# A change to a kernel

A Trainium2 kernel in raw Bass. Each change is traced through the code before it is run; then its result is given, and at the end why.

## The inputs

From the reference program:

~~~python
kernel_name = 'mk_gnn_preln_d2_gnn_r8_a7d9f8'
~~~

The reference program's inputs, by name, type and shape:

~~~text
x: float32 [12500, 32]
src: int32 [400000]
dst: int32 [400000]
edge_attr_16: float32 [400000, 16]
edge_weight: float32 [400000]
L0_gnn_W_bond: float32 [16, 1024]
L0_gnn_b_bond: float32 [1024]
L0_gnn_W_ih: float32 [96, 32]
L0_gnn_W_hh: float32 [96, 32]
L0_gnn_b_ih: float32 [96]
L0_gnn_b_hh: float32 [96]
~~~

## The kernel

This version passes the check below. Parts that the changes do not touch are left out, as marked.

~~~python
from contextlib import ExitStack
import concourse.bass as bass
from concourse import mybir
F32 = mybir.dt.float32
BF16 = mybir.dt.bfloat16
I32 = mybir.dt.int32
ALU = mybir.AluOpType
ACT = mybir.ActivationFunctionType
AX = mybir.AxisListType
P = 128
STEPS = 4
CH = 4
NQ = 4
QP = P // NQ
CPT = QP // CH
J1 = 25
JG = 5
J2 = 16
J3 = P // CPT
GI = 4
GB = 7
BIG = 1 << 23
EPS = 1e-5
W_ONE, W_DST, W_WEIGHT, W_POS_D, W_LO_D, W3 = 16, 17, 18, 19, 20, 21
K1 = 17
def up(a, b):
    return -(-a // b) * b
class Chain:
    def __init__(self, engine, sem, base=0):
        self.engine, self.sem, self.base, self.n = engine, sem, base, 0
    def __call__(self, instruction):
        instruction.then_inc(self.sem, 1)
        self.n += 1
        self.engine.wait_ge(self.sem, self.base + self.n)
def pairs(engine, total, body):
    with engine.Fori(0, total // 2) as i:
        body(i * 2, 0, i)
        body(i * 2 + 1, 1, i)
    if total % 2:
        body(total - 1, 0, total // 2)
def pairs_after_first(engine, total, body):
    body(0, 0, 0, True)
    if total > 2:
        with engine.Fori(0, (total - 1) // 2) as i:
            body(i * 2 + 1, 1, i, False)
            body(i * 2 + 2, 0, i + 1, False)
    if total % 2 == 0:
        body(total - 1, 1, total // 2 - 1, False)
def gnn_program(nc, x, src, dst, attr, weight, w_bond, b_bond, w_ih, w_hh, b_ih, b_hh, out):
    N, D = x.shape
    E = src.shape[0]
    KA = attr.shape[1]
    assert D == 32 and KA == 16 and E % (P * J1) == 0
    HB = up(N, P) // P
    HG = up(HB, GB)
    NG = HG // GB
    T1 = E // P
    IT1 = T1 // J1
    T2 = up(T1 + HB, 2 * J2)
    IT2 = T2 // J2
    T3 = up(-(-(E + N * (CH - 1)) // P), 2 * GI * J3)
    IT3 = T3 // J3
    QS = T3 * QP
    QC = QS // CH
    NCH = NQ * QC
    FULL = N // P
    REST = N - FULL * P
    NT = J3 * CPT
    NGR = IT3 // GI
    GW = GI * NT
    assert T3 * P < BIG and T2 * P < BIG and HB <= P and HB * D <= 7 * 512 and NT == P and T2 % 4 == 0
    r3 = nc.dram_tensor("edges_by_node", [T3 * P, W3], F32).ap()
    m2_all = nc.dram_tensor("messages_by_bucket", [T2 * P + GI * P * J3, D + 1], F32).ap()
    m2 = m2_all[0:T2 * P]
    st = nc.dram_tensor("chunk_sums", [NCH, D], F32).ap()
    ht = nc.dram_tensor("h_table", [HG * P, D], F32).ap()
    gx = nc.dram_tensor("g_by_chunk", [NCH, D], F32).ap()
    gs = nc.dram_tensor("g_of_every_chunk", [NCH, D], F32).ap()
    flags = nc.dram_tensor("carry_flags", [NCH, 1], F32).ap()
    outer = ExitStack()
    with outer:
        def sem(name):
            return outer.enter_context(nc.semaphore(name))
        def alloc(stack):
            def sb(name, shape, dt=F32):
                return stack.enter_context(nc.sbuf_tensor(name, shape, dt))
            def pb(name, shape, dt=F32):
                return stack.enter_context(nc.psum_tensor(name, shape, dt))
            return sb, pb
        sb, _ = alloc(outer)
        iota_b = sb("iota_b", [P, P], BF16)
        iota1_b = sb("iota1_b", [P, P], BF16)
        iota1_f = sb("iota1_f", [P, P])
        part_f = sb("part_f", [P, 1])
        ident_f = sb("ident_f", [P, P])
        ident_b = sb("ident_b", [P, P], BF16)
        after_b = sb("after_b", [P, P], BF16)
        rest_b = sb("rest_b", [P, P], BF16)
        before_f = sb("before_f", [P, P])
        before_b = sb("before_b", [P, P], BF16)
        ones_f = sb("ones_f", [P, P])
        minus2 = sb("minus2", [P, 1])
        ones_b = sb("ones_b", [P, P], BF16)
        zrow = sb("zrow", [P, 1])
        pack_d = sb("pack_d", [1, T2 // 4], I32)
        node_s = sb("node_s", [P, P])
# ... lines 107 to 114 left out
        s_seen = sem("waits_seen")
        def hold(engine):
            engine.sem_inc(s_seen, 1)
        def hi_registers(eng, pack, word):
            w = eng.value_load(pack[0:1, bass.ds(word, 1)], min_val=0, max_val=(1 << 28) - 1)
            return [nc.s_assert_within((w // (1 << (7 * k))) % 128, 0, HB - 1,
                                       skip_runtime_bounds_check_because="buckets are numbered below HB")
                    for k in range(4)]
        with ExitStack() as sort:
# ... lines 124 to 129 left out
            def onehots(eng, out, key, width):
                n = out.shape[1]
                return eng.tensor_tensor(out, iota_b[:, 0:width].unsqueeze(1).broadcast_to([P, n, width]),
                                         key.unsqueeze(2).broadcast_to([P, n, width]), ALU.is_equal)
            def of(keys, it):
                return keys[:, bass.ds(it, 1), :].rearrange("p a u -> p (a u)")
            s_keys = sem("keys_loaded")
            s_iota = sem("iotas_made")
# ... lines 138 to 146 left out
            with ExitStack() as c1:
# ... lines 148 to 151 left out
                oh_d = [sb(f"oh_d{b}", [P, J1, P], BF16) for b in range(2)]
                dist = sb("distance", [P, J1, P], BF16)
                key_v = [sb(f"key_v{b}", [P, 3, J1], BF16) for b in range(2)]
                neg = [sb(f"neg_lo_d{b}", [P, J1]) for b in range(2)]
                key_i = sb("key_i", [P, IT1, J1], I32)
                tmp_i = sb("tmp_i", [P, IT1, J1], I32)
                zeros = sb("zeros", [P, 3200])
                one_fill = sb("one_fill", [P, NCH // P])
                iota_f = sb("iota_f", [P, P])
                iota_i = sb("iota_i", [P, P], I32)
                part_i = sb("part_i", [P, 1], I32)
                pnode_s = pb("pnode_s", [P, P])
                pnode_d = pb("pnode_d", [P, P])
                block = c1.enter_context(nc.Block())
                @block.sync
                def _(sp):
                    sp.dma_start(key_i[:], src.rearrange("(i p u) -> p i u", p=P, u=J1)).then_inc(s_keys, 16)
                    sp.wait_ge(s_split, 1)
                    sp.dma_start(key_i[:], dst.rearrange("(i p u) -> p i u", p=P, u=J1)).then_inc(s_keys, 16)
                    sp.wait_ge(s_zero, 1)
                    n = 0
                    for table in (r3, m2, gx):
                        flat = table.rearrange("(p a) w -> p (a w)", p=P)
                        for at in range(0, flat.shape[1], 3200):
                            m = min(3200, flat.shape[1] - at)
                            sp.dma_start(flat[:, at:at + m], zeros[:, 0:m]).then_inc(s_fill, 16)
                            n += 1
                    sp.dma_start(flags.rearrange("(p a) w -> p (a w)", p=P), one_fill[:]).then_inc(s_fill, 16)
                    sp.wait_ge(s_fill, 16 * (n + 1))
                @block.gpsimd
                def _(pool):
                    pool.iota(iota_i[:], [[1, P]], base=0, channel_multiplier=0).then_inc(s_iota, 1)
                    pool.iota(part_i[:], [[1, 1]], base=0, channel_multiplier=1).then_inc(s_iota, 1)
                    pool.memset(zeros[:], 0.0).then_inc(s_iota, 1)
                    pool.memset(one_fill[:], 1.0).then_inc(s_iota, 1)
                    pool.wait_ge(s_iota, 4)
                    pool.sem_inc(s_zero, 1)
                @block.vector
                def _(dve):
                    ch = Chain(dve, s_cv, steps_v[0])
                    dve.wait_ge(s_iota, 2)
                    ch(dve.tensor_copy(iota_f[:], iota_i[:]))
                    ch(dve.tensor_copy(iota_b[:], iota_i[:]))
                    ch(dve.tensor_copy(part_f[:], part_i[:]))
                    ch(dve.tensor_scalar(iota1_f[:], iota_f[:], 1.0, None, ALU.add))
                    ch(dve.tensor_scalar(ident_f[:], iota_f[:], part_f[:, 0:1], None, ALU.is_equal))
                    ch(dve.tensor_copy(ident_b[:], ident_f[:]))
                    ch(dve.tensor_scalar(before_f[:], iota_f[:], part_f[:, 0:1], None, ALU.is_gt))
                    ch(dve.tensor_copy(before_b[:], before_f[:]))
                    ch(dve.tensor_scalar(after_b[:], iota_f[:], part_f[:, 0:1], None, ALU.is_lt))
                    ch(dve.tensor_scalar(rest_b[:], iota_f[:], part_f[:, 0:1], None, ALU.is_le))
                    ch(dve.memset(ones_f[:], 1.0))
                    ch(dve.memset(minus2[:], -2.0))
                    ch(dve.memset(zrow[:], 0.0))
                    ch(dve.memset(oh_s[1][:, 0, :], 0.0))
                    dve.sem_inc(s_const, 1)
                    for keys in (lo_s, hi_s, lo_d, hi_d):
                        ch(dve.memset(keys[:, IT1], 0.0))
                    for n, (hi, lo) in enumerate(((hi_s, lo_s), (hi_d, lo_d))):
                        dve.wait_ge(s_keys, 16 * (n + 1))
                        ch(dve.tensor_scalar(tmp_i[:], key_i[:], 7, None, ALU.logical_shift_right))
                        ch(dve.tensor_copy(hi[:, 0:IT1], tmp_i[:]))
                        ch(dve.tensor_scalar(tmp_i[:], key_i[:], 127, None, ALU.bitwise_and))
                        ch(dve.tensor_copy(lo[:, 0:IT1], tmp_i[:]))
                        dve.sem_inc(s_split, 1)
                    base = steps_v[0] + ch.n
                    def build(it, b, i):
                        dve.wait_ge(s_cnt, it + 1)
                        st_ = Chain(dve, s_cv, it * 3 + base)
                        for k, key in enumerate((lo_s, hi_s, hi_d)):
                            st_(dve.tensor_copy(key_v[b][:, k, :], of(key, it)))
                        onehots(dve, oh_s[b][:], key_v[b][:, 0, :], P)
                        onehots(dve, oh_hs[b][:], key_v[b][:, 1, :], HB)
                        onehots(dve, oh_hd[b][:], key_v[b][:, 2, :], HB).then_inc(s_oh_v, 1)
                    pairs(dve, IT1, build)
                    ch.n += 3 * IT1
                    dve.wait_ge(s_cnt, IT1 + 2)
                    ch(dve.tensor_copy(node_s[:, 0:HB], pnode_s[:, 0:HB]))
                    ch(dve.tensor_copy(node_d[:, 0:HB], pnode_d[:, 0:HB]))
                    steps_v[0] += ch.n
                @block.scalar
                def _(act):
                    act.wait_ge(s_split, 2)
                    def build(it, b, i):
                        act.wait_ge(s_cnt, it + 1)
                        act.mul(neg[b][:], of(lo_d, it), -1.0).then_inc(s_neg, 1)
                        act.wait_ge(s_neg, it + 1)
                        act.wait_ge(s_oh_a, it)
                        for u in range(J1):
                            last = act.activation(dist[:, u, :], iota_b[:], ACT.Abs, bias=neg[b][:, u:u + 1], scale=1.0)
                        last.then_inc(s_dist, 1)
                        act.wait_ge(s_dist, it + 1)
                        act.activation(oh_d[b][:], dist[:], ACT.Relu, bias=ones_f[:, 0:1], scale=-1.0).then_inc(s_oh_a, 1)
                    pairs(act, IT1, build)
                @block.tensor
                def _(pe):
                    pe.wait_ge(s_const, 1)
                    for acc in (pnode_s, pnode_d):
                        clear = pe.matmul(acc[:], oh_s[1][:, 0, :], ident_b[:], start=True, stop=False, skip_group_check=True)
                    clear.then_inc(s_cnt, 2)
                    def count(it, b, i):
                        pe.wait_ge(s_oh_v, it + 1)
                        pe.wait_ge(s_oh_a, it + 1)
                        for u in range(J1):
                            pe.matmul(pnode_s[:, 0:HB], oh_s[b][:, u, :], oh_hs[b][:, u, :], start=False, stop=False, skip_group_check=True)
                            last = pe.matmul(pnode_d[:, 0:HB], oh_d[b][:, u, :], oh_hd[b][:, u, :], start=False, stop=False, skip_group_check=True)
                        last.then_inc(s_cnt, 1)
                    pairs(pe, IT1, count)
            sb, _ = alloc(sort)
# ... lines 261 to 264 left out
            s_pp = sem("sums_in_psum")
            with ExitStack() as c2:
                sb, pb = alloc(c2)
                tile_i = sb("tile_i", [P, T2], I32)
# ... lines 269 to 284 left out
                def _(pool):
                    pool.iota(tile_i[:], [[1, T2]], base=0, channel_multiplier=0).then_inc(s_io2, 1)
                    pool.iota(spare_i[:].rearrange("p j u -> p (j u)"), [[1, GI * J3]], base=T2 * P, channel_multiplier=GI * J3).then_inc(s_io2, 1)
                @block.vector
                def _(dve):
# ... lines 290 to 300 left out
                    ch(dve.tensor_tensor_scan(starts[:], one, t1[:], 0.0, ALU.mult, ALU.add))
                    ch(dve.tensor_tensor(starts[:], starts[:], t1[:], ALU.subtract))
                    product("transpose", ps[0:HB, 0:P], starts[:])
                    ch(dve.tensor_copy(tb[0:HB, :], ps[0:HB, 0:1]))
# ... lines 305 to 324 left out
                    ch(dve.tensor_tensor_scan(first[:], one, colsum[:], 0.0, ALU.mult, ALU.add))
                    ch(dve.tensor_tensor(first[:], first[:], colsum[:], ALU.subtract))
                    product(ps[:, 0:HB], before_f[:], nchunk[:])
                    ch(dve.tensor_tensor(first[:], first[:], ps[:, 0:HB], ALU.add))
# ... lines 329 to 347 left out
                def _(pe):
                    for n, job in enumerate(jobs):
                        pe.wait_ge(s_pv, n + 1)
                        if job[0] == "transpose":
                            pe.transpose(job[1], job[2], ident_f[:]).then_inc(s_pp, 1)
                        else:
                            pe.matmul(job[0], job[1], job[2], start=True, stop=True).then_inc(s_pp, 1)
            s_ld = [sem(f"edges_loaded{b}") for b in range(2)]
            s_row = sem("rows_made")
# ... lines 357 to 376 left out
            with ExitStack() as c3:
# ... lines 378 to 408 left out
                LS = QP.bit_length() - 1
                L3 = J3.bit_length() - 1
                L2 = J2.bit_length() - 1
                def ring(b, u):
                    return (b * J1 + u) % 2
                @block.sync
                def _(sp):
                    def load(it, b, i):
                        sp.wait_ge(s_row, it + 1)
                        e = bass.ds(it * (P * J1), P * J1)
                        sp.dma_start(at_[b][:], attr[e, :].rearrange("(p u) k -> p u k", p=P)).then_inc(s_ld[b], 16)
                        sp.dma_start(wt[b][:], weight[e].rearrange("(p u) -> p u", p=P)).then_inc(s_ld[b], 16)
                        sp.dma_start(di[b][:], dst[e].rearrange("(p u) -> p u", p=P)).then_inc(s_ld[b], 16)
                    pairs(sp, IT1, load)
                @block.tensor
                def _(pe):
                    pe.matmul(nextf[:, 0:HB], ident_f[:], slots[:], start=True, stop=False, skip_group_check=True)
                    pe.matmul(nextb[:, 0:HB], ident_f[:], starts[:], start=True, stop=False, skip_group_check=True).then_inc(s_init, 1)
                    def body(it, b, i):
                        def turn(u):
                            k = ring(b, u)
                            if u <= 1:
                                pe.wait_ge(s_ob, it * J1 + u + 1)
                            if u == 0:
                                hold(pe)
                                pe.transpose(ptp[k][0:2 * J1, 1, :], key_v[b][:].rearrange("p a u -> p (a u)"), ident_b[:])
                            pe.transpose(ptp[k][:, 0, :], o_lo[b][:, u, :], ident_b[:]).then_inc(s_tp, 1)
                        def rest(u):
                            pe.wait_ge(s_bxr, it * J1 + u + 1)
                            pe.matmul(nextb[:, 0:HB], rest_b[:], o_bd[b][:, u, :], start=False, stop=False, skip_group_check=True)
                        turn(0)
                        for u in range(J1):
                            t, k = it * J1 + u, ring(b, u)
                            if u:
                                rest(u - 1)
                            if u == 0:
                                pe.wait_ge(s_obd, t + 1)
                            pe.matmul(nextb[:, 0:HB], before_b[:], o_bd[b][:, u, :], start=False, stop=False,
                                      skip_group_check=True).then_inc(s_bx, 1)
                            if u + 1 < J1:
                                turn(u + 1)
                            pe.wait_ge(s_ev, t + 3)
                            pe.matmul(psame[k][:, 0:P], row_of[:, u, :], key_t[b][:], start=True, stop=True).then_inc(s_same, 1)
                            pe.wait_ge(s_nf, t + 1)
                            pe.matmul(nextf[:, 0:HB], o_lo[b][:, u, :], o_hi[b][:, u, :], start=False, stop=False,
                                      skip_group_check=True).then_inc(s_add, 1)
                            pe.matmul(plook[k][:, 0:HB], ot_f[k][:], nfs[k][:], start=True, stop=True).then_inc(s_look, 1)
                        rest(J1 - 1)
                    pe.sem_inc(s_look, 2)
                    pairs(pe, IT1, body)
                @block.scalar
                def _(act):
                    act.sem_inc(s_row, 2)
                    act.sem_inc(s_ev, 2)
                    act.wait_ge(s_init, 1)
                    def negate(it, b):
                        act.mul(negd[b][:], of(hi_d, it), -1.0).then_inc(s_nd, 1)
                    def build_bd(it, b, u):
                        t, k = it * J1 + u, ring(b, u)
                        if u == 0:
                            act.wait_ge(s_nd, it + 1)
                        act.activation(distd[k][:], iota_b[:, 0:HB], ACT.Abs, bias=negd[b][:, u:u + 1], scale=1.0).then_inc(s_dd, 1)
                        act.wait_ge(s_dd, t + 1)
                        act.activation(o_bd[b][:, u, :], distd[k][:], ACT.Relu, bias=ones_f[:, 0:1], scale=-1.0).then_inc(s_obd, 1)
                    negate(0, 0)
                    build_bd(0, 0, 0)
                    build_bd(0, 0, 1)
                    def body(it, b, i):
                        def copy(u):
                            t, k = it * J1 + u, ring(b, u)
                            act.wait_ge(s_tp, t + 1)
                            if u == 0:
                                act.copy(key_t[b][:], ptp[k][0:2 * J1, 1, :])
                            act.copy(ot_f[k][:], ptp[k][:, 0, :]).then_inc(s_ev, 1)
                        copy(0)
                        for u in range(J1):
                            t, k = it * J1 + u, ring(b, u)
                            act.wait_ge(s_add, t)
                            act.copy(nfs[k][:], nextf[:, 0:HB]).then_inc(s_nf, 1)
                            if u + 1 < J1:
                                copy(u + 1)
                            if u == J1 - 3:
                                negate(it + 1, 1 - b)
                            if u + 2 < J1:
                                build_bd(it, b, u + 2)
                            else:
                                build_bd(it + 1, 1 - b, u + 2 - J1)
                        act.wait_ge(s_ld[b], i * 48 + 48)
                        act.wait_ge(s_sc[b], i * (16 * J1))
                        act.copy(row[b][:, :, 0:KA], at_[b][:])
                        act.copy(row[b][:, :, W_WEIGHT], wt[b][:])
                        act.copy(row[b][:, :, W_DST].bitcast(I32), di[b][:])
                        act.add(row[b][:, :, W_LO_D], of(lo_d, it), 1.0).then_inc(s_row, 1)
                    pairs(act, IT1, body)
                @block.vector
                def _(dve):
                    KP = 18
                    AHEAD = 3
# ... lines 507 to 509 left out
                    for u in range(J1):
                        c0(dve.tensor_scalar(row_of[:, u, :], part_f[0:2 * J1, 0:1].broadcast_to([2 * J1, P]), float(u), float(P),
                                             ALU.is_equal, ALU.mult))
                        c0(dve.scalar_tensor_tensor(out=row_of[:, u, :], in0=part_f[0:2 * J1, 0:1].broadcast_to([2 * J1, P]),
                                                    scalar=float(u + J1), in1=row_of[:, u, :], op0=ALU.is_equal, op1=ALU.add))
                    base = c0.n
                    dve.sem_inc(s_lr, 2)
# ... lines 517 to 528 left out
                    def build(it, b, u):
                        dve.tensor_scalar(o_lo[b][:, u, :], iota_b[:], key_f[b][:, 0, u:u + 1], None, ALU.is_equal)
                        dve.tensor_scalar(o_hi[b][:, u, 0:HB], iota_b[:, 0:HB], key_f[b][:, 1, u:u + 1], None, ALU.is_equal).then_inc(s_ob, 1)
                    def place_r3_a(ch, b):
                        ch(dve.tensor_tensor(slot[:], look[b][:], rep_[b][:], ALU.add))
# ... lines 534 to 550 left out
                    def place_m2_a(ch, b):
                        ch(dve.tensor_copy(si[:], bpos[b][:]))
                        ch(dve.tensor_scalar(ti[:], si[:], 7, J2 - 1, ALU.logical_shift_right, ALU.bitwise_and))
                    def place_m2_b(ch, b):
                        pos = row[b][:, :, W_POS_D].bitcast(I32)
# ... lines 556 to 571 left out
                    def body(it, b, i, first):
                        ch = Chain(dve, s_v3, (it - 1) * KP + base) if not first else None
                        for u in range(J1):
# ... lines 575 to 579 left out
                            dve.scalar_tensor_tensor(out=psame[k][:, 0:P], in0=psame[k][:, 0:P], scalar=key_f[b][:, 2, u:u + 1],
                                                     in1=after_b[:], op0=ALU.is_equal, op1=ALU.mult,
                                                     accum_out=rep_[b][:, u:u + 1]).then_inc(s_rp, 1)
                            if u == J1 - AHEAD - 1:
# ... lines 584 to 601 left out
                def _(pool):
                    for h in range(HB):
                        pool.indirect_dma_start(
                            out=flags, out_offset=bass.IndirectOffsetOnAxis(ap=flag_at[:, h:h + 1], axis=0),
                            in_=zrow[:], in_offset=None, bounds_check=NCH - 1, oob_is_err=False).then_inc(s_flag, 16)
                    def scatter(it, b, i):
                        pool.wait_ge(s_row, it + 3)
                        pool.wait_ge(s_place, it + 3)
                        hold(pool)
                        for u in range(J1):
                            pool.indirect_dma_start(
                                out=r3, out_offset=bass.IndirectOffsetOnAxis(ap=place[b][:, u:u + 1], axis=0),
                                in_=row[b][:, u, :], in_offset=None).then_inc(s_sc[b], 16)
                    pairs(pool, IT1, scatter)
                    pool.wait_ge(s_sc[0], 16 * J1 * ((IT1 + 1) // 2))
                    pool.wait_ge(s_sc[1], 16 * J1 * (IT1 // 2))
                    pool.wait_ge(s_flag, 16 * HB)
        lay = ExitStack()
        with lay:
# ... lines 621 to 649 left out
            def node_rows(table, rows):
                return table[0:rows].rearrange("(h l) d -> l h d", l=P)
# ... lines 652 to 663 left out
                def _(sp):
                    sp.wait_ge(s_xz, 1)
                    n = 1
                    sp.dma_start(xs[:, 0:FULL, :], node_rows(x, FULL * P)).then_inc(s_x, 16)
                    if REST:
                        sp.dma_start(xs[0:REST, FULL, :], x[FULL * P:N, :]).then_inc(s_x, 16)
                        n = 2
                    sp.wait_ge(s_wz, 1)
                    for q in range(NQ):
                        rows = wl[q * D:(q + 1) * D]
                        sp.dma_start(rows[:, 0:KA, :], w_bond.rearrange("k (i j) -> i k j", j=D)).then_inc(s_w, 16)
                        sp.dma_start(rows[:, KA, :], b_bond.rearrange("(i j) -> i j", j=D)).then_inc(s_w, 16)
                    sp.dma_start(wg[0:D], w_ih.rearrange("(b g) j -> g b j", g=D)).then_inc(s_w, 16)
                    sp.dma_start(wg[D:2 * D], w_hh.rearrange("(b g) j -> g b j", g=D)).then_inc(s_w, 16)
                    sp.dma_start(wx[2 * D:2 * D + 1, 0:3 * D], b_ih.rearrange("(a g) -> a g", a=1)).then_inc(s_w, 16)
                    sp.dma_start(wx[2 * D + 1:2 * D + 2, 0:2 * D], b_hh[0:2 * D].rearrange("(a g) -> a g", a=1)).then_inc(s_w, 16)
                    sp.dma_start(wx[2 * D + 1:2 * D + 2, 3 * D:4 * D], b_hh[2 * D:3 * D].rearrange("(a g) -> a g", a=1)).then_inc(s_w, 16)
                    sp.wait_ge(s_xz, 2)
                    sp.dma_start(node_rows(ht, HG * P), cat[:, :, D:2 * D]).then_inc(s_h0, 16)
                    sp.wait_ge(s_h0, 16)
                @block.scalar
                def _(act):
                    act.wait_ge(s_sq, 1)
                    act.sqrt(var[:], var[:]).then_inc(s_sqd, 1)
                @block.vector
                def _(dve):
                    ch = Chain(dve, s_cv, steps_v[0])
                    ch(dve.memset(xs[:, FULL:HG, :], 0.0)) if FULL < HG else None
                    dve.sem_inc(s_xz, 1)
                    ch(dve.memset(wx[:], 0.0))
                    dve.sem_inc(s_wz, 1)
                    ch(dve.memset(wb[:], 0.0))
                    ch(dve.memset(cat[:], 1.0))
                    ch(dve.tensor_copy(pni[:], part_f[:]))
                    ch(dve.tensor_scalar(pni[:], pni[:], QP - 1, CH.bit_length() - 1, ALU.bitwise_and, ALU.logical_shift_right))
                    ch(dve.tensor_copy(pn[:], pni[:]))
                    ch(dve.tensor_scalar(mask4[:], iota1_f[:, 0:CPT], -1.0, pn[:, 0:1], ALU.add, ALU.is_equal))
                    dve.wait_ge(s_x, 16 * (2 if REST else 1))
                    norm_relu(dve, ch, xs[:], cat[:, :, D:2 * D], tmp[:])
                    dve.sem_inc(s_xz, 1)
                    dve.wait_ge(s_w, 16 * (2 * NQ + 5))
                    ch(dve.transpose(wlt[:].rearrange("p k j -> p (k j)"), wl[:].rearrange("p k j -> p (k j)")))
                    for q in range(NQ):
                        a = q * D
                        ch(dve.tensor_copy(wb[a:a + D, :, a:a + D], wlt[a:a + D]))
                    ch(dve.transpose(wgt[:].rearrange("p k j -> p (k j)"), wg[:].rearrange("p k j -> p (k j)")))
                    ch(dve.tensor_copy(wx[0:D, 0:3 * D], wgt[0:D].rearrange("p k j -> p (k j)")))
                    ch(dve.tensor_copy(wx[D:2 * D, 0:2 * D], wgt[D:2 * D, 0:2].rearrange("p k j -> p (k j)")))
                    ch(dve.tensor_copy(wx[D:2 * D, 3 * D:4 * D], wgt[D:2 * D, 2]))
                    steps_v[0] += ch.n
# ... lines 714 to 740 left out
            GPB = 2
            NB = J3 // GPB
            RING = 4
            KC = K1 * CPT
            with ExitStack() as c7:
# ... lines 746 to 768 left out
                def nsteps(eng, body):
                    with eng.Fori(0, STEPS) as s:
                        body(s)
# ... lines 772 to 778 left out
                def _(sp):
                    def step(s):
                        def group(n0, ng, b, i, g, past):
                            for j in range(GI):
                                sp.wait_ge(s_a, n0 + j + 1)
                                sp.wait_ge(s_hb, n0 + j + 1)
                                sp.dma_start(rec[j][:], rows3[bass.ds(g * GI + j, 1)].rearrange("a p w -> (a p) w")).then_inc(s_rec[j], 16)
                            sp.wait_ge(s_scan, ng + 1)
                            sp.dma_start(fl[b][:], flag_rows[bass.ds(g, 1)].rearrange("a q c -> (a q) c")
                                         .unsqueeze(1).broadcast_to([NQ, QP, GW])).then_inc(s_fl[b], 16)
                        groups_of_step(sp, s, group)
                        for b in range(2):
                            sp.wait_ge(s_st[b], s * (32 * NGR) + 32 * NGR)
                        for q in range(NQ - 1):
                            sp.dma_start(cr[:, q, :], st[QC * (q + 1) - 1:QC * (q + 1), :].broadcast_to([P, D])).then_inc(s_cr, 16)
                        for g in range(NG):
                            sp.wait_ge(s_new, s * NG + g + 1)
                            sp.dma_start(ht[g * GB * P:(g + 1) * GB * P].rearrange("(h l) d -> l h d", l=P),
                                         cat[:, g * GB:(g + 1) * GB, D:2 * D]).then_inc(s_hw, 16)
                        sp.wait_ge(s_hw, s * (16 * NG) + 16 * NG)
                        hold(sp)
                    nsteps(sp, step)
                @block.gpsimd
                def _(pool):
                    def step(s):
                        pool.wait_ge(s_hw, s * (16 * NG))
                        hold(pool)
                        def group(n0, ng, b, i, g, past):
                            for j in range(GI):
                                pool.wait_ge(s_rec[j], ng * 16 + 16)
                                pool.wait_ge(s_hb, n0 + j + 1)
                                hold(pool)
                                for u in range(J3):
                                    if u % (J3 // 2) == 0 and not (past == 0 and j < 2):
                                        pool.wait_ge(s_t, n0 * NB + (j * NB + NB + (NB // 2 if u else 0)))
                                        hold(pool)
                                    pool.indirect_dma_start(
                                        out=hb[j][:, u, :], out_offset=None, in_=ht,
                                        in_offset=bass.IndirectOffsetOnAxis(ap=rec[j][:, u, W_DST:W_DST + 1].bitcast(I32), axis=0)
                                    ).then_inc(s_hg[j], 16)
                        groups_of_step(pool, s, group)
                        for b in range(2):
                            pool.wait_ge(s_st[b], s * (32 * NGR) + 32 * NGR)
                        hold(pool)
                        for g in range(NG):
                            for h in range(g * GB, (g + 1) * GB):
                                pool.indirect_dma_start(
                                    out=sums[:, h, :], out_offset=None, in_=st,
                                    in_offset=bass.IndirectOffsetOnAxis(ap=last_chunk[:, h:h + 1], axis=0)).then_inc(s_g[g], 16)
                    nsteps(pool, step)
                @block.vector
                def _(dve):
                    K = 2 * (NQ - 1) * NG + 3 * NG
# ... lines 832 to 842 left out
                    def step(s):
# ... lines 844 to 873 left out
                        group(s * IT3 + GI, s * NGR + 1, 1, 0, 1, 1)
                        with dve.Fori(1, NGR // 2) as i:
                            make_a(s * IT3 + i * (2 * GI), s * NGR + i * 2, 0, 0)
                            group(s * IT3 + i * (2 * GI), s * NGR + i * 2, 0, i, i * 2, 2)
# ... lines 878 to 899 left out
                        def update(g):
# ... lines 901 to 905 left out
                            dve.wait_ge(s_tanh, s * NG + g + 1)
                            ch(dve.tensor_tensor(tw[:], h, tn[:], ALU.subtract))
                            ch(dve.tensor_tensor(tw[:], tw[:], rz[:, :, D:2 * D], ALU.mult))
                            dve.tensor_tensor(h, tw[:], tn[:], ALU.add).then_inc(s_new, 1)
                            dve.wait_ge(s_new, s * NG + g + 1)
                        aggregate(0)
                        for g in range(NG):
                            if g + 1 < NG:
                                aggregate(g + 1)
                            update(g)
                        assert ch.n == (2 * (NQ - 1)) * NG + 3 * NG == K, (ch.n, K)
                    nsteps(dve, step)
                @block.tensor
                def _(pe):
                    pe.sem_inc(s_t, 2 * NB)
                    pe.sem_inc(s_msg, 2)
                    pe.sem_inc(s_tr, 2)
                    def step(s):
                        def weigh(ng, b, copied, part):
                            if part == 0:
                                pe.wait_ge(s_ts, copied)
                                pe.wait_ge(s_scan, ng + 2)
                            for k in range(K1 * part // GI, K1 * (part + 1) // GI):
                                last = pe.matmul(pm[:, 0:GW], wb[:, k, :], ts[b][:, k, :], start=(k == 0), stop=(k == K1 - 1))
                            if part == GI - 1:
                                last.then_inc(s_msg, 1)
                        def turn_scan(ng, b):
                            pe.wait_ge(s_scan, ng + 3)
                            pe.wait_ge(s_sc, ng + 1)
                            hold(pe)
                            for t in range(GI):
                                last = pe.transpose(px[:, t, :], sc[b][:, t * NT:(t + 1) * NT], ident_f[:])
                            last.then_inc(s_tr, 1)
                        def group(n0, ng, b, i, g_, past):
                            for j in range(GI):
                                pe.wait_ge(s_a, n0 + (j + GI + 1))
                                pe.wait_ge(s_hb, n0 + (j + GI + 1))
                                for g in range(NB):
                                    if g == NB // 2 and past:
                                        weigh(ng - 1, 1 - b, n0 * NB + RING, j)
                                    if g == NB // 2 and j == 2 and past == 2:
                                        turn_scan(ng - 2, b)
                                    pe.wait_ge(s_ts, n0 * NB + (j * NB + g + 1))
                                    for u in range(g * GPB, (g + 1) * GPB):
                                        at = (u - g * GPB) * KC
                                        last = pe.matmul(pt[g % RING][:, at:at + KC], hq[j % 2][:, u, :, :].rearrange("p q d -> p (q d)"),
                                                         am[j % 2][:, u, :, :].rearrange("p k c -> p (k c)"), start=True, stop=True)
                                    last.then_inc(s_t, 1)
                        groups_of_step(pe, s, group)
                        turn_scan(s * NGR + NGR - 2, 0)
                        for part in range(GI):
                            weigh(s * NGR + NGR - 1, 1, s * (IT3 * NB) + IT3 * NB + RING, part)
                        turn_scan(s * NGR + NGR - 1, 1)
                        for g in range(NG):
                            pe.wait_ge(s_agg, s * NG + g + 1)
                            pe.wait_ge(s_ct, s * NG + g)
                            for h in range(GB):
                                last = pe.transpose(pt[h // 4][0:2 * D + 2, (h % 4) * P:(h % 4 + 1) * P],
                                                    cat[:, g * GB + h, :], ident_f[:])
                            last.then_inc(s_catt, 1)
                            pe.wait_ge(s_ct, s * NG + g + 1)
                            pe.wait_ge(s_pre, s * NG + g)
                            for h in range(GB):
                                last = pe.matmul(pg[:, h, :], ct[:, h, :], wx[:], start=True, stop=True)
                            last.then_inc(s_gate, 1)
                    nsteps(pe, step)
                @block.scalar
                def _(act):
                    act.sem_inc(s_ts, RING)
                    act.sem_inc(s_sc, 1)
                    def step(s):
                        def store(ng, b, uses, g_):
                            act.wait_ge(s_tr, ng + 3)
                            act.wait_ge(s_st[b], uses * (16 * GI))
                            act.copy(sct[b][:], px[:]).then_inc(s_sc, 1)
                            act.wait_ge(s_sc, ng + 2)
                            for t in range(GI):
                                act.dma_start(st_rows[bass.ds(g_ * GI + t, 1)].rearrange("a c q d -> (a c) q d"),
                                              sct[b][:, t, :].rearrange("c (q d) -> c q d", d=D)).then_inc(s_st[b], 16)
                        def group(n0, ng, b, i, g_, past):
                            act.wait_ge(s_msg, ng + 1)
                            for j in range(GI):
                                for g in range(NB):
                                    if j == 3 and g == 2 and past == 2:
                                        store(ng - 2, b, s * (NGR // 2) + i - 1, g_ - 2)
                                    act.wait_ge(s_t, n0 * NB + (j * NB + g + 1 + 2 * NB))
                                    w = GPB * CPT
                                    at = j * NT + g * w
                                    act.copy(ts[b][:, :, at:at + w].rearrange("p k (u c) -> p u k c", c=CPT),
                                             pt[g % RING][:, 0:GPB * KC].rearrange("p (u k c) -> p u k c", u=GPB, k=K1)
                                             ).then_inc(s_ts, 1)
                        groups_of_step(act, s, group)
                        store(s * NGR + NGR - 2, 0, s * (NGR // 2) + NGR // 2 - 1, NGR - 2)
                        store(s * NGR + NGR - 1, 1, s * (NGR // 2) + NGR // 2 - 1, NGR - 1)
                        for g in range(NG):
                            act.wait_ge(s_catt, s * NG + g + 1)
                            act.wait_ge(s_gate, s * NG + g)
                            act.copy(ct[:, 0:4, :], pt[0][0:2 * D + 2, :].rearrange("p (h l) -> p h l", l=P))
                            act.copy(ct[:, 4:GB, :], pt[1][0:2 * D + 2, 0:(GB - 4) * P].rearrange("p (h l) -> p h l", l=P)).then_inc(s_ct, 1)
                            act.wait_ge(s_gate, s * NG + g + 1)
                            act.wait_ge(s_new, s * NG + g)
                            act.activation(rz[:], pg[:, 0:GB, 0:2 * D], ACT.Sigmoid).then_inc(s_sig, 1)
                            act.wait_ge(s_pre, s * NG + g + 1)
                            act.activation(tn[:], tn[:], ACT.Tanh).then_inc(s_tanh, 1)
                    nsteps(act, step)
# ... lines 1011 to 1033 left out
            with ExitStack() as c8:
# ... lines 1035 to 1053 left out
                MP = 6
                def message_groups(eng, spread, rows):
                    spread(0, 0, 0)
                    with eng.Fori(0, NGR // 2 - 1) as i:
                        spread(i * 2 + 1, 1, i)
                        rows(i * 2, 0, i)
# ... lines 1060 to 1065 left out
                def _(sp):
                    sp.wait_ge(s_xz2, 1)
                    sp.dma_start(xs[:, 0:FULL, :], node_rows(x, FULL * P)).then_inc(s_x2, 16)
                    if REST:
                        sp.dma_start(xs[0:REST, FULL, :], x[FULL * P:N, :]).then_inc(s_x2, 16)
                    sp.wait_ge(s_gs, 16 * HB)
                    def spread(g, b, i):
                        sp.wait_ge(s_gt, g + 1)
                        for j in range(GI):
                            sp.dma_start(gl[b][:, j, :].rearrange("c (q d) -> c q d", d=D),
                                         gx_rows[bass.ds(g * GI + j, 1)].rearrange("a c q d -> (a c) q d")).then_inc(s_gl[b], 16)
                        sp.wait_ge(s_gsc, g + 1)
                        sp.dma_start(fl[b][:], flag_rows[bass.ds(g, 1)].rearrange("a q c -> (a q) c")
                                     .unsqueeze(1).broadcast_to([NQ, QP, GW])).then_inc(s_fl2[b], 16)
                    def rows(g, b, i):
                        for j in range(GI):
                            sp.wait_ge(s_mm, (g * GI + j) * MP + MP)
                            sp.dma_start(rec[j][:], rows3[bass.ds(g * GI + j, 1)].rearrange("a p w -> (a p) w")).then_inc(s_rl[j], 16)
                            if j == 0:
                                sp.wait_ge(s_gst[b], i * (16 * GI) + 16 * GI)
                            sp.dma_start(ge[j][:].rearrange("p u d -> p (u d)"),
                                         gs_chunks[bass.ds(g * GI + j, 1)].rearrange("a k w -> (a k) w")
                                         .unsqueeze(1).broadcast_to([NQ * CPT, CH, J3 * D])).then_inc(s_ge[j], 16)
                    message_groups(sp, spread, rows)
# ... lines 1090 to 1148 left out
                def _(act):
                    for n in (2, 3):
                        act.wait_ge(s_sq, n)
                        act.sqrt(var[:], var[:]).then_inc(s_sqd, 1)
                    act.sem_inc(s_gc, 1)
                    def spread(g, b, i):
                        act.wait_ge(s_gtb, g + 3)
                        act.wait_ge(s_gst[b], i * (16 * GI))
                        act.copy(gc[b][:], pgb[:]).then_inc(s_gc, 1)
                        act.wait_ge(s_gc, g + 2)
                        for t in range(GI):
                            act.dma_start(gs_rows[bass.ds(g * GI + t, 1)].rearrange("a k q d -> (a k) q d"),
                                          gc[b][:, t, :].rearrange("c (q d) -> c q d", d=D)).then_inc(s_gst[b], 16)
                    message_groups(act, spread, lambda g, b, i: None)
                    for b in range(2):
                        act.wait_ge(s_gst[b], 16 * GI * (NGR // 2))
                @block.tensor
                def _(pe):
                    pe.wait_ge(s_sv, 1)
                    pe.matmul(pgb[:, 0, 0:1], sv[:].rearrange("p q d -> p (q d)"), ones_f[:, 0:1], start=True, stop=True).then_inc(s_ini, 1)
                    pe.sem_inc(s_gt, 2)
                    pe.sem_inc(s_gtb, 2)
                    def spread(g, b, i):
                        pe.wait_ge(s_gl[b], i * (16 * GI) + 16 * GI)
                        pe.wait_ge(s_gsc, g + 2)
                        hold(pe)
                        for j in range(GI):
                            last = pe.transpose(pgt[:, j * NT:(j + 1) * NT], gl[b][:, j, :], ident_f[:])
                        last.then_inc(s_gt, 1)
                        pe.wait_ge(s_gpm, g + 1)
                        pe.wait_ge(s_gc, g + 1)
                        hold(pe)
                        for j in range(GI):
                            last = pe.transpose(pgb[:, j, :], gpm[:, j, :], ident_f[:])
                        last.then_inc(s_gtb, 1)
                    message_groups(pe, spread, lambda g, b, i: None)
                @block.gpsimd
                def _(pool):
                    pool.wait_ge(s_g7, 1)
                    for h in range(HB):
                        pool.indirect_dma_start(
                            out=gx, out_offset=bass.IndirectOffsetOnAxis(ap=flag_at[:, h:h + 1], axis=0),
                            in_=sums[:, h, :], in_offset=None, bounds_check=NCH - 1, oob_is_err=False).then_inc(s_gs, 16)
                    def rows(g, b, i):
                        for j in range(GI):
                            pool.wait_ge(s_mm, (g * GI + j) * MP + (MP * GI + MP))
                            hold(pool)
                            for u in range(J3):
                                pool.indirect_dma_start(
                                    out=m2_all, out_offset=bass.IndirectOffsetOnAxis(ap=ix[j][:, u:u + 1], axis=0),
                                    in_=ms[j][:, u, :], in_offset=None).then_inc(s_ms[j], 16)
                    message_groups(pool, lambda g, b, i: None, rows)
                    for j in range(GI):
                        pool.wait_ge(s_ms[j], 16 * J3 * NGR)
            s_ldn = [sem(f"messages_loaded{b}") for b in range(2)]
            s_on = sem("onehots_n")
            s_sum = sem("messages_summed")
            s_acc0 = sem("sums_cleared")
            s_z8 = sem("zeros_8")
            s_y = sem("y_made")
            s_out = sem("out_stored")
            rows8 = m2.rearrange("(i p u) w -> i p (u w)", p=P, u=J2)
            with ExitStack() as c9:
                sb, pb = alloc(c9)
                mr = [sb(f"mr{b}", [P, J2, D + 1]) for b in range(2)]
                on = [sb(f"on{b}", [P, J2, P]) for b in range(2)]
                zero = sb("zero8", [P, 512])
                y = sb("y", [P, HB, D])
                acc = pb("node_sums", [P, 7 * 512])
                block = c9.enter_context(nc.Block())
                G = J2 // 4
                @block.sync
                def _(sp):
                    def load(it, b, i):
                        sp.wait_ge(s_sum, it + 1)
                        sp.dma_start(mr[b][:], rows8[bass.ds(it, 1)].rearrange("a p w -> (a p) w")).then_inc(s_ldn[b], 16)
                    pairs(sp, IT2, load)
                    sp.wait_ge(s_y, 1)
                    n = 0
                    if FULL:
                        sp.dma_start(node_rows(out, FULL * P), y[:, 0:FULL, :]).then_inc(s_out, 16)
                        n += 16
                    if REST:
                        sp.dma_start(out[FULL * P:N, :], y[0:REST, FULL, :]).then_inc(s_out, 16)
                        n += 16
                    sp.wait_ge(s_out, n)
                @block.vector
                def _(dve):
                    dve.memset(zero[:], 0.0).then_inc(s_z8, 1)
                    def build(it, b, i):
                        dve.wait_ge(s_ldn[b], i * 16 + 16)
                        dve.wait_ge(s_sum, it + 1)
                        for u in range(J2):
                            last = dve.tensor_scalar(on[b][:, u, :], iota1_f[:], mr[b][:, u, D:D + 1], None, ALU.is_equal)
                        last.then_inc(s_on, 1)
                    pairs(dve, IT2, build)
                    dve.wait_ge(s_sum, IT2 + 2)
                    ch = Chain(dve, s_cv, steps_v[0])
                    ch(dve.tensor_tensor(y[:], acc[:, 0:HB * D].rearrange("p (h d) -> p h d", d=D),
                                         dis[:, 0:HB].unsqueeze(2).broadcast_to([P, HB, D]), ALU.mult))
                    dve.tensor_tensor(y[:], y[:], xs[:, 0:HB, :], ALU.add).then_inc(s_y, 1)
                @block.tensor
                def _(pe):
                    pe.sem_inc(s_sum, 2)
                    pe.wait_ge(s_z8, 1)
                    for k in range(7):
                        pe.matmul(acc[:, 512 * k:512 * k + 512], zero[:, 0:P], zero[:], start=True, stop=False, skip_group_check=True)
                    def body(it, b, i):
                        regs = [hi_registers(pe, pack_d, it * G + g) for g in range(G)]
                        pe.wait_ge(s_on, it + 1)
                        for u in range(J2):
                            last = pe.matmul(acc[:, bass.ds(regs[u // 4][u % 4] * D, D)], on[b][:, u, :], mr[b][:, u, 0:D],
                                             start=False, stop=False, skip_group_check=True)
                        last.then_inc(s_sum, 1)
                    pairs(pe, IT2, body)
_INS = ["x", "src", "dst", "edge_attr_16", "edge_weight", "L0_gnn_W_bond", "L0_gnn_b_bond", "L0_gnn_W_ih",
        "L0_gnn_W_hh", "L0_gnn_b_ih", "L0_gnn_b_hh"]
def kernel(**inputs):
    import numpy as _np
    import concourse.bacc as _bacc
    from concourse import mybir as _mybir
    from concourse.bass_utils import run_bass_kernel_spmd as _run
    nc = _bacc.Bacc("TRN2", target_bir_lowering=False, num_devices=1)
    arrays, args = {}, []
    for name in _INS:
        a = _np.ascontiguousarray(inputs[name])
        arrays[f"in_{name}_dram"] = a
        args.append(nc.dram_tensor(f"in_{name}_dram", a.shape, _mybir.dt.from_np(a.dtype), kind="ExternalInput").ap())
    shape = inputs["x"].shape
    args.append(nc.dram_tensor("out_0_dram", shape, _mybir.dt.float32, kind="ExternalOutput").ap())
    gnn_program(nc, *args)
    r = _run(nc, [arrays], core_ids=[0])
    return r.results[0]["out_0_dram"]
~~~

## The check

Each version is built for the chip and then run in the instruction-level simulator with its race detector on. The run must end, and the outputs must be finite and agree with the reference within bounds. A version can fail by a data race, a semaphore race, a deadlock, NaN or inf, wrong values, a read of memory that it has not written, or a refusal by the build. The simulator fills memory that was never written with NaN and refuses most reads of bytes that still belong to an earlier tile.

## Change 1, to the kernel above

~~~diff
--- before.py
+++ after.py
@@ -58,6 +58,7 @@
     IT1 = T1 // J1
     T2 = up(T1 + HB, 2 * J2)
     IT2 = T2 // J2
+    assert IT2 % 2 == 0
     T3 = up(-(-(E + N * (CH - 1)) // P), 2 * GI * J3)
     IT3 = T3 // J3
     QS = T3 * QP
@@ -1202,6 +1203,10 @@
                         pool.wait_ge(s_ms[j], 16 * J3 * NGR)
             s_ldn = [sem(f"messages_loaded{b}") for b in range(2)]
             s_on = sem("onehots_n")
+            s_p1 = sem("first_parts")
+            s_r1 = sem("first_rests")
+            s_p2 = sem("second_parts")
+            s_p3 = sem("third_parts")
             s_sum = sem("messages_summed")
             s_acc0 = sem("sums_cleared")
             s_z8 = sem("zeros_8")
@@ -1211,7 +1216,9 @@
             with ExitStack() as c9:
                 sb, pb = alloc(c9)
                 mr = [sb(f"mr{b}", [P, J2, D + 1]) for b in range(2)]
-                on = [sb(f"on{b}", [P, J2, P]) for b in range(2)]
+                on = [sb(f"on{b}", [P, J2, P], BF16) for b in range(2)]
+                parts = [sb(f"message_parts{b}", [P, 3, J2, D], BF16) for b in range(2)]
+                rest = [sb(f"message_rest{b}", [P, J2, D]) for b in range(2)]
                 zero = sb("zero8", [P, 512])
                 y = sb("y", [P, HB, D])
                 acc = pb("node_sums", [P, 7 * 512])
@@ -1237,16 +1244,38 @@
                     dve.memset(zero[:], 0.0).then_inc(s_z8, 1)
                     def build(it, b, i):
                         dve.wait_ge(s_ldn[b], i * 16 + 16)
+                        dve.wait_ge(s_p1, it + 1)
+                        dve.tensor_tensor(rest[b][:], mr[b][:, :, 0:D], parts[b][:, 0], ALU.subtract).then_inc(s_r1, 1)
                         dve.wait_ge(s_sum, it + 1)
                         for u in range(J2):
-                            last = dve.tensor_scalar(on[b][:, u, :], iota1_f[:], mr[b][:, u, D:D + 1], None, ALU.is_equal)
+                            last = dve.tensor_scalar(on[b][:, u, :], iota1_b[:], mr[b][:, u, D:D + 1], None, ALU.is_equal)
                         last.then_inc(s_on, 1)
+                        dve.wait_ge(s_p2, it + 1)
+                        dve.tensor_tensor(parts[b][:, 2], rest[b][:], parts[b][:, 1], ALU.subtract).then_inc(s_p3, 1)
                     pairs(dve, IT2, build)
                     dve.wait_ge(s_sum, IT2 + 2)
                     ch = Chain(dve, s_cv, steps_v[0])
                     ch(dve.tensor_tensor(y[:], acc[:, 0:HB * D].rearrange("p (h d) -> p h d", d=D),
                                          dis[:, 0:HB].unsqueeze(2).broadcast_to([P, HB, D]), ALU.mult))
                     dve.tensor_tensor(y[:], y[:], xs[:, 0:HB, :], ALU.add).then_inc(s_y, 1)
+                @block.scalar
+                def _(act):
+                    def first_part(it, b, i):
+                        act.wait_ge(s_ldn[b], i * 16 + 16)
+                        act.wait_ge(s_sum, it + 1)
+                        act.copy(parts[b][:, 0], mr[b][:, :, 0:D]).then_inc(s_p1, 1)
+                    def second_part(it, b):
+                        act.wait_ge(s_r1, it + 1)
+                        act.copy(parts[b][:, 1], rest[b][:]).then_inc(s_p2, 1)
+                    first_part(0, 0, 0)
+                    with act.Fori(0, IT2 // 2 - 1) as i:
+                        second_part(i * 2, 0)
+                        first_part(i * 2 + 1, 1, i)
+                        second_part(i * 2 + 1, 1)
+                        first_part(i * 2 + 2, 0, i + 1)
+                    second_part(IT2 - 2, 0)
+                    first_part(IT2 - 1, 1, IT2 // 2 - 1)
+                    second_part(IT2 - 1, 1)
                 @block.tensor
                 def _(pe):
                     pe.sem_inc(s_sum, 2)
@@ -1256,9 +1285,12 @@
                     def body(it, b, i):
                         regs = [hi_registers(pe, pack_d, it * G + g) for g in range(G)]
                         pe.wait_ge(s_on, it + 1)
+                        pe.wait_ge(s_p3, it + 1)
+                        hold(pe)
                         for u in range(J2):
-                            last = pe.matmul(acc[:, bass.ds(regs[u // 4][u % 4] * D, D)], on[b][:, u, :], mr[b][:, u, 0:D],
-                                             start=False, stop=False, skip_group_check=True)
+                            for k in range(3):
+                                last = pe.matmul(acc[:, bass.ds(regs[u // 4][u % 4] * D, D)], on[b][:, u, :], parts[b][:, k, u, :],
+                                                 start=False, stop=False, skip_group_check=True)
                         last.then_inc(s_sum, 1)
                     pairs(pe, IT2, body)
 _INS = ["x", "src", "dst", "edge_attr_16", "edge_weight", "L0_gnn_W_bond", "L0_gnn_b_bond", "L0_gnn_W_ih",
~~~

### Trace

1. The diff in order.
 - `assert IT2 % 2 == 0` is a build-time check.
 - Four semaphores are added: `s_p1`, `s_r1`, `s_p2`, `s_p3`.
 - `on` becomes BF16. `parts[b]` is [P, 3, J2, D] BF16 and `rest[b]` is [P, J2, D] F32.
 - DVE `build` gains two subtractions, and its one-hot source moves from `iota1_f` to `iota1_b`.
 - A scalar block is added with `first_part` and `second_part`.
 - PE waits also on `s_p3`, holds, and multiplies by three bf16 parts instead of `mr`.

2. The assert: `T2 = up(T1 + HB, 2 * J2)` is a multiple of 32, and `IT2 = T2 // 16`, so `IT2` is even and at least 2. It holds.

3. Space per partition: `on` goes from 2 × 16 × 128 × 4 = 16384 bytes to 8192. `parts` takes 2 × 3 × 16 × 32 × 2 = 6144 and `rest` 2 × 16 × 32 × 4 = 4096. The growth is 2048 bytes, in a scope opened after c8 closes. The total cannot be formed from the printed lines, and the growth is small.

4. Do the ACT trips cover each `it` once, in order?
 - With IT2 = 6 the order is fp0; loop i=0: sp0, fp1, sp1, fp2; i=1: sp2, fp3, sp3, fp4; tail: sp4, fp5 with i=2, sp5.
 - Buffers are it % 2 and load thresholds are i*16+16: fp4 passes i+1 = 2 and waits for 48, the third load of buffer 0. fp5 waits for 48 on buffer 1.
 - The indices are right.

5. Can the new waits form a cycle?
 - Trip 0: `s_sum` is 2 from `pe.sem_inc`, so fp0 needs only `s_ldn[0]` ≥ 16. `s_p1` becomes 1, DVE subtracts, and `s_r1` becomes 1. sp0 runs and `s_p2` becomes 1. DVE builds the one-hots, and the third part brings `s_p3` to 1. PE body 0 brings `s_sum` to 3.
 - fp1 needs `s_sum` ≥ 2, already true. fp2 needs 3, which body 0 gives. Body 0 depends only on sp0 and DVE build 0, both ahead of fp2 in their queues.
 - A middle trip, fp4, needs 5, given by body 2, which depends on sp2 and build 2; both precede it. The last, fp5, needs 6, from body 3, which needs sp3.
 - Every wait points back to earlier work, so no deadlock appears.

6. Is `parts[b]` overwritten while it is read?
 - fp(it) waits `s_sum` ≥ it+1, which is 2 plus bodies 0 to it-2. PE's reads of the same buffer at it-2 are over.
 - DVE's read of `parts[b][:, 0]` at it-2 ended before `s_r1`, hence before sp, `s_p2`, `s_p3` and that body.
 - sp(it) follows through `s_r1`. The third write sits after DVE's own `dve.wait_ge(s_sum, it + 1)`.
 - All three slices are ordered.

7. Is `rest[b]` safe, since DVE writes it before its `s_sum` wait?
 - The write at `it` waits `s_p1` ≥ it+1. fp(it) had waited for body it-2, which had waited for `s_p3` ≥ it-1. Both old readers, sp(it-2) and the third subtraction, are therefore complete.
 - DVE rereads `rest` in the third subtraction. The Trainium skill says the DRAIN does not make a same-engine read-after-write safe on DVE. Here `dve.wait_ge(s_p2, it + 1)` intervenes, and sp(it) waited `s_r1`, so the write has completed.

8. Is `mr[b]` reloaded too early?
 - The load at it+2 waits `s_sum` ≥ it+3, which is body it. That body waits `s_on` and `s_p3` for `it`.
 - `s_p3` follows fp's read and the first subtraction; `s_on` follows the one-hot reads of column D.
 - No `s_ldn[b]` increment of the next load can come before ACT and DVE consume the current one.
 - Each new semaphore has a single incrementing engine and is waited on cumulatively, so no two different increments can satisfy a wait in the wrong order.

9. Operand legality.
 - The ACT copies and the DVE subtractions use SBUF tensors starting at partition 0, and mixed dtypes are converted to fp32 inside.
 - Both matmul operands are bf16: `on[b][:, u, :]` is 128 by 128 and the moving slice is 128 by 32.
 - PSUM output stays fp32 in `acc`, 7 banks cleared by `start=True` matmuls. The three `start=False` matmuls add to it in PE order.
 - The head, middle and tail in bf16 together carry about 24 bits, so the split itself is accurate. The numbers 1 to 128 are exact in bf16.

10. Who writes `iota1_b` before the new read `dve.tensor_scalar(on[b][:, u, :], iota1_b[:], ...)`?
 - It is allocated as `iota1_b = sb("iota1_b", [P, P], BF16)` in the outer scope.
 - The constants section in c1 is printed in full. It writes `iota_f`, `iota_b`, `part_f`, `iota1_f`, `ident_f`, `ident_b`, `before_f`, `before_b`, `after_b`, `rest_b`, `ones_f`, `minus2` and `zrow`.
 - The line that makes the plus-one table is `ch(dve.tensor_scalar(iota1_f[:], iota_f[:], 1.0, None, ALU.add))`, which targets the F32 tile only. Nothing copies it to `iota1_b`.
 - The old c9 read `iota1_f`, and `mask4` also reads `iota1_f`. No printed line reads or writes `iota1_b` apart from its allocation.
 - The diff adds no write. Left-out DVE lines in c2, c3 and c7 could hold one, and are not guessed at.

11. What follows from step 10? At it=0, once `s_ldn[0]`, `s_p1` and `s_sum` pass, DVE reads 128 bf16 values per partition from bytes that no printed instruction wrote under that name. The outer allocation lives throughout, so no other tile's write fills those bytes. The simulator holds NaN there. The read takes place on every schedule, before any product enters `acc`. Were the compare merely to give zeros, the sums would be lost as well.

12. The remaining place is `hold(pe)`, which only raises `s_seen` after the two waits. It adds no dependency, and the register loads before it are unchanged.

13. Weighing: the three-engine pipeline closes in order, lifetime and precision, and its riskiest write, `rest[b]`, is closed by the `s_p1` wait. The one open fault is the unwritten constant `iota1_b`, certain on every schedule if the printed setup is all of it. The forecast is a read of never-written memory at the first one-hot in c9, with a reservation for an initialisation in the left-out lines.

Verdict before the run: it reads memory that it has not written, or goes out of bounds (chance of passing: 31 in 100).

### Result

The version read memory that it had not written, or went out of bounds.

~~~text
RuntimeError: Attempt to read data for sbuf tensor iota1_b (id: 7) accessed memory that's uninitialized
~~~

## Trying a fix

Step 10 of the trace found this: the message's `sbuf tensor iota1_b (id: 7)`, "uninitialized", is the table that the new c9 one-hots read. A repair can fill it with 1 to 128. Beside the `iota1_f` write, the values already exist and the chain orders the copy.

~~~diff
--- before.py
+++ after.py
@@ -196,4 +196,5 @@
                     ch(dve.tensor_copy(part_f[:], part_i[:]))
                     ch(dve.tensor_scalar(iota1_f[:], iota_f[:], 1.0, None, ALU.add))
+                    ch(dve.tensor_copy(iota1_b[:], iota1_f[:]))
                     ch(dve.tensor_scalar(ident_f[:], iota_f[:], part_f[:, 0:1], None, ALU.is_equal))
                     ch(dve.tensor_copy(ident_b[:], ident_f[:]))
~~~

The copy runs once in c1, after the chain's wait for `iota1_f`, and fills all 128 columns exactly. It adds one `s_cv` step, which `ch.n` carries into `base` and `steps_v[0]`; a left-out fixed count would be upset, but none is likely. No space is added. The three-part pipeline in c9 has not yet run past its first one-hot, so a hidden race or shape fault remains possible, though steps 5 to 8 hold. Chance of passing: 89 in 100.

The patched version passed the check.

The run confirms that filling the tile in c1 removes the refusal and that the three-engine pipeline behind it completes with values in bounds; the patched version was not run on a chip. The patch cures the fault and gives up nothing of the change: the bf16 one-hots and the three parts stay. The forecast's "none is likely", about a fixed count in left-out lines, rested on a guess; the run met no such count.

## Why change 1 failed

The rule that decides the case is the simulator's, in the check as printed: a version can fail by a read of memory that it has not written. Before the change the c9 one-hots read the filled F32 tile, so the unwritten bf16 one did no harm.

A chip would be harmed too (not run): leftover bytes would be compared with column `D` of `mr`, so the one-hot matrices and the node sums would not be the intended ones.

The trace in hindsight. Step 10 decided it, by asking who writes the bf16 table before its new read, and step 11 followed the read to the simulator's refusal. Recounted, the numbers hold: 2048 bytes of growth (6144 + 4096 − 8192), `s_sum` thresholds 3, 5 and 6 for trips 2, 4 and 5, and load threshold 48 for trips 4 and 5.

Step 10 left open whether omitted DVE lines in c2, c3 or c7 initialise the tile; the message closes that doubt. The patched version keeps the pipeline that steps 4 to 9 cleared, and its pass agrees with them for the simulator.

To carry over. When a change makes an instruction read a tile that it did not read before, look for the instruction that fills that tile before the read; an allocation is not a write, and neither is a write to a tile with a similar name.
